# A change to a kernel

A Trainium2 kernel in raw Bass. Each change is traced through the code before it is run; then its result is given, and at the end why.

## The kernel

This version passes the check below. Parts that the changes do not touch are left out, as marked.

~~~python
import math
from contextlib import ExitStack
import concourse.bass as bass
from concourse import mybir
P = 128
F32 = mybir.dt.float32
I32 = mybir.dt.int32
U32 = mybir.dt.uint32
ALU = mybir.AluOpType
ACT = mybir.ActivationFunctionType
AX = mybir.AxisListType
EPS = 1e-5
GT = 4
GS = 4
LC = 7
AHEAD = 4
XF = 3
XP = 5
XR = 9
XW = 3
XY = 6
SCATTER_AT = 11
ADD_AT = 8
CONSTS = 17
FIRST_LIST = 4
LIST_STEP = 4
FINISH_GAP = 3.45
TILE_GAP = 1.75
def plan(NB, NG, NJ, NE):
    done_at = []
    for n in range(NB - 1):
        g = int((NG * GT * P * math.sqrt((NB - 1 - n) / NB) - 1024) // (GT * P))
        done_at.append(NG - 1 - max(g, 0))
    done_at.append(NG - 1)
    finish = []
    for n in range(NB - 1):
        finish.append(max(done_at[n] + 1, AHEAD + math.ceil(FINISH_GAP * n), finish[-1] + 3 if finish else 0))
    finish.append(NG)
    lists = []
    for n in [*range(FIRST_LIST, NB - 2, LIST_STEP), NB - 2]:
        lists.append((n, 2 * (n + 1) - (NE - 1)))
    lists.append((NB - 1, NJ))
    begin, list_of = [], []
    at = 0.0
    for c, (n, upto) in enumerate(lists):
        ready = finish[n] + SCATTER_AT + 2
        for j in range(len(begin), upto):
            at = max(at + (TILE_GAP if at < NG else 1.0), ready)
            begin.append(math.ceil(at))
            list_of.append(c)
    return done_at, finish, lists, begin, list_of
def build(nc, x, src, dst, w_self, w_neigh, b_gnn, gamma, beta, w_r, b_r, w1, b1, w2, b2, out):
    NP, D = x.shape
    NB = NP // P
    NT = src.shape[1]
    NG = NT // GT
    DK = D // P
    NE, _, H = w1.shape
    HK = H // P
    R = D + 2
    NJ = (2 * NP + NE * (P - 1)) // P
    CAP = NP + P
    LC_N = NB // LC
    assert NB % LC == 0 and NG % GS == 0 and NJ <= P and DK == 2 and NE == 8
    done_at, finish, lists, begin, list_of = plan(NB, NG, NJ, NE)
    END = begin[-1] + ADD_AT + 1
    table = nc.dram_tensor("feature_table", [NP, D], F32, kind="Internal").ap()
    rows_tab = nc.dram_tensor("expert_rows", [NE * CAP + P, R], F32, kind="Internal").ap()
    def load_values(engine, row, most, **check):
        return nc.values_load_multi_w_load_instructions(row, engines=[engine], min_val=0, max_val=most, **check)[1]
    unchecked = {"skip_runtime_bounds_check_because": "worked out on the chip from node numbers, within these bounds"}
    with ExitStack() as ctx:
        def sb(name, shape, dt=F32):
            return ctx.enter_context(nc.sbuf_tensor(name, shape, dt))
        def sem(name):
            return ctx.enter_context(nc.semaphore(name))
        bank = [ctx.enter_context(nc.psum_tensor(f"bank{i}", [P, 512], F32)) for i in range(8)]
        turned_b, hidden_b, result_b, sums_b, product_b, small_b = bank[2:8]
        heap = sb("heap", [P, NB * D])
        xs = heap[:, :].rearrange("p (b d) -> p b d", b=NB)
        w2_sb = heap[:, 0:HK * NE * D].rearrange("p (k e d) -> p k e d", k=HK, e=NE)
        behind = HK * NE * D
        w1_of = [heap[:, behind + s * DK * H:behind + (s + 1) * DK * H].rearrange("p (k h) -> p k h", k=DK) for s in range(XW)]
        behind += XW * DK * H
        hid = [heap[:, behind + s * H:behind + (s + 1) * H].rearrange("p (k t) -> p k t", k=HK) for s in range(2)]
# ... lines 86 to 97 left out
        b1_sb = sb("b1_sb", [P, NE, HK])
        b2_sb = sb("b2_sb", [P, NE, D])
# ... lines 100 to 107 left out
        half = sb("half", [P, 2])
        signs = sb("signs", [P, 2])
# ... lines 110 to 130 left out
        xf = [sb(f"xf{s}", [P, D]) for s in range(XF)]
# ... lines 132 to 135 left out
        normal_t = [sb(f"normal_t{s}", [P, DK, P]) for s in range(2)]
# ... lines 137 to 144 left out
        choice = [sb(f"choice{s}", [P, 2, NE]) for s in range(2)]
        both = [sb(f"both{s}", [P, NE]) for s in range(2)]
        lead = [sb(f"lead{s}", [P, 1]) for s in range(2)]
        share = [sb(f"share{s}", [P, 1]) for s in range(2)]
# ... lines 149 to 153 left out
        full_i = sb("full_i", [1, NE], I32)
        fresh = sb("fresh", [1, NE])
        upto = sb("upto", [1, NE + 1])
        handed = sb("handed", [1, NE])
        tile_0 = sb("tile_0", [1, NE + 1])
        tile_d = sb("tile_d", [1, NE])
        reach = sb("reach", [1, NJ, NE])
        list_f = sb("list_f", [1, 2, NJ])
        list_i = sb("list_i", [1, NJ, 2], I32)
        end_i = sb("end_i", [1, NE], I32)
        row = [sb(f"row{s}", [P, R]) for s in range(XR)]
        row_t = [sb(f"row_t{s}", [P, DK, P]) for s in range(2)]
        y_out = [sb(f"y_out{s}", [P, D]) for s in range(XY)]
        small_in, dst_in, src_in, w2_in, b_in = (sem(n) for n in ("small_in", "dst_in", "src_in", "w2_in", "b_in"))
        x_in = [sem(f"x_in{c}") for c in range(LC_N)]
        consts, agg_zero, ring_ones = (sem(n) for n in ("consts", "agg_zero", "ring_ones"))
        var_ready, root_ready, stats_ready, feat_ready = (sem(n) for n in ("var_ready", "root_ready", "stats_ready", "feat_ready"))
# ... lines 171 to 183 left out
                def one(n):
                    return sem(f"{name}_{n}")
                def ring_of(n, depth):
                    return [sem(f"{name}_{n}{s}") for s in range(depth if planned else 1)]
# ... lines 188 to 228 left out
            def slot(self, n, depth):
                return n % depth if self.planned else 0
            def use(self, n, depth):
                return n // depth + 1 if self.planned else n + 1
            def freed(self, n, depth):
                return max(n - depth + 1, 0) if self.planned else n
        main, again = Pass("p", True), Pass("r", False)
        block = ctx.enter_context(nc.Block())
        def nodes(t, b):
            return t[bass.ds(b * P, P), :]
        def in_slot(t):
            return [j for j in range(NJ) if begin[j] == t]
        def stage_in(t, k):
            return [n for n in range(NB) if finish[n] + k == t]
        list_at = {n: c for c, (n, upto_n) in enumerate(lists)}
        @block.sync
        def _(sp):
            def hold(s, v):
                if isinstance(v, int) and v == 0:
                    return
                sp.wait_ge(s, v)
                if not isinstance(v, int):
                    sp.sem_inc(gate_sp, 1)
# ... lines 252 to 272 left out
            def load_nodes(S, n, b):
                s = S.slot(n, XF)
                hold(S.normal, S.freed(n, XF))
                hold(S.x1_out[s], 16 * (S.use(n, XF) - 1))
                sp.dma_start(xf[s][:, :], nodes(x, b)).then_inc(S.node_in[s], 16)
                sp.dma_start(ff[s][:, :], nodes(table, b)).then_inc(S.node_in[s], 16)
            def store_x1(S, n, b):
                s = S.slot(n, XF)
                hold(S.x1_set, n + 1)
                sp.dma_start(nodes(out, b), xf[s][:, :]).then_inc(S.x1_out[s], 16)
            def all_placed(S, n):
                if S.planned:
                    for m in range(max(n - XP + 1, 0), n + 1):
                        sp.wait_ge(S.scattered[m % XP], 32 * (m // XP + 1))
                else:
                    sp.wait_ge(S.scattered[0], 32 * (n + 1))
            def close_lists(S, n_lists):
                sp.wait_ge(S.listed, n_lists)
                for e0 in range(0, NE, 4):
                    ends = load_values(mybir.EngineType.SP, end_i[0:1, e0:e0 + 4], NE * CAP - P, **unchecked)
                    for end in ends:
                        sp.dma_start(rows_tab[bass.ds(end, P), :], empty_row[:, :]).then_inc(S.ends_out, 16)
                sp.wait_ge(S.ends_out, 16 * NE)
            def load_tile(S, j):
                s, w = S.slot(j, XR), S.slot(j, XW)
                hold(S.y_added, 16 * S.freed(j, XR))
                hold(S.hidden, S.freed(j, XW))
                e, = load_values(mybir.EngineType.SP, list_i[0:1, bass.ds(j, 1), 0], NE - 1, **unchecked)
                at, = load_values(mybir.EngineType.SP, list_i[0:1, bass.ds(j, 1), 1], NE * CAP, **unchecked)
                sp.dma_start(row[s][:, :], rows_tab[bass.ds(at, P), :]).then_inc(S.row_in[s], 16)
                for k in range(DK):
                    sp.dma_start(w1_of[w][:, k, :], w1[bass.ds(e, 1), k * P:(k + 1) * P, :].rearrange("o p h -> p (o h)")).then_inc(S.w1_in[w], 16)
            load_nodes(main, 0, NB - 1)
            for k in range(HK):
                sp.dma_start(w2_sb[:, k, :, :], w2[:, k * P:(k + 1) * P, :].rearrange("e p d -> p e d")).then_inc(w2_in, 16)
            sp.dma_start(b1_sb[:, :, :], b1).then_inc(b_in, 16)
            sp.dma_start(b2_sb[:, :, :], b2.broadcast_to([P, NE * D]).rearrange("p (e d) -> p e d", e=NE)).then_inc(b_in, 16)
            seen = -1
            for t in range(END):
                for n in stage_in(t, 2):
                    store_x1(main, n, NB - 1 - n)
                for n in stage_in(t, -2):
                    if n:
                        load_nodes(main, n, NB - 1 - n)
                for j in in_slot(t + 2):
                    c = list_of[j]
                    if c > seen:
                        all_placed(main, lists[c][0])
                        if c == len(lists) - 1:
                            close_lists(main, c + 1)
                        sp.wait_ge(main.listed, c + 1)
                        seen = c
                    load_tile(main, j)
            sp.wait_ge(trash_out, 32)
            n_miss = sp.value_load(missed_i[0:1, 0:1], min_val=0, max_val=2 * NT * P)
            with sp.If(n_miss > 0):
                sp.wait_ge(edges_done, 1)
                load_nodes(again, 0, 0)
                store_x1(again, 0, 0)
                with sp.Fori(1, NB) as n:
                    load_nodes(again, n, n)
                    store_x1(again, n, n)
                all_placed(again, NB - 1)
                close_lists(again, 1)
                load_tile(again, 0)
                with sp.Fori(1, NJ) as j:
                    load_tile(again, j)
        @block.gpsimd
        def _(pool):
            def hold(s, v):
                if isinstance(v, int) and v == 0:
                    return
                pool.wait_ge(s, v)
                if not isinstance(v, int):
                    pool.sem_inc(gate_pool, 1)
# ... lines 348 to 353 left out
            pool.iota(rows_128[:, :], [[P, P]], base=0, channel_multiplier=0, **precise).then_inc(consts, 1)
            pool.memset(half[:, :], 0.5).then_inc(consts, 1)
            pool.memset(signs[:, 0:1], 0.5).then_inc(consts, 1)
            pool.memset(signs[:, 1:2], -0.5).then_inc(consts, 1)
            pool.memset(eps_2[:, :], EPS * EPS).then_inc(consts, 1)
# ... lines 359 to 370 left out
            def gather(t):
                g, q = NG - 1 - t, t % GS
                if t >= GS:
                    pool.wait_ge(summed, t - GS + 1)
                for i in range(GT):
                    k = g * GT + i
                    pool.indirect_dma_start(ring[:, q * GT + i, 0:D], None, table,
                                            bass.IndirectOffsetOnAxis(src_sb[:, k:k + 1], 0)).then_inc(gathered[q], 16)
            def scatter_rows(S, n):
                s = S.slot(n, XP)
                hold(S.second, n + 1)
                hold(S.rows_set, n + 1)
                for c in range(2):
                    pool.indirect_dma_start(rows_tab, bass.IndirectOffsetOnAxis(slot_i[s][:, c:c + 1], 0),
                                            rows[s][:, c, :], None).then_inc(S.scattered[s], 16)
            def x1_stored(S, n):
                if S.planned:
                    for m in range(max(n - XF + 1, 0), n + 1):
                        pool.wait_ge(S.x1_out[m % XF], 16 * (m // XF + 1))
                else:
                    pool.wait_ge(S.x1_out[0], 16 * (n + 1))
            def add_rows(S, j):
                hold(S.y_added, 16 * j)
                hold(S.y_set, j + 1)
                pool.indirect_dma_start(out, bass.IndirectOffsetOnAxis(row[S.slot(j, XR)][:, D + 1:R].bitcast(I32), 0),
                                        y_out[S.slot(j, XY)][:, :], None, compute_op=ALU.add).then_inc(S.y_added, 16)
            pool.wait_ge(src_in, 16)
            pool.wait_ge(table_out, 16 * LC_N)
            pool.wait_ge(ring_ones, 1)
            seen = -1
            for t in range(END):
                if t < NG:
                    gather(t)
                for n in stage_in(t, SCATTER_AT):
                    scatter_rows(main, n)
                for j in in_slot(t - ADD_AT):
                    if list_of[j] > seen:
                        seen = list_of[j]
                        x1_stored(main, lists[seen][0])
                        pool.wait_ge(trash_out, 32)
                    add_rows(main, j)
            pool.wait_ge(main.y_added, 16 * NJ)
            n_miss = pool.value_load(missed_i[0:1, 0:1], min_val=0, max_val=2 * NT * P)
            with pool.If(n_miss > 0):
# ... lines 415 to 420 left out
                                            bass.IndirectOffsetOnAxis(idx[:, 0:1], 0)).then_inc(m_gathered, 16)
                scatter_rows(again, 0)
                with pool.Fori(1, NB) as n:
                    scatter_rows(again, n)
                x1_stored(again, NB - 1)
                add_rows(again, 0)
                with pool.Fori(1, NJ) as j:
                    add_rows(again, j)
                pool.wait_ge(again.y_added, 16 * NJ)
        @block.scalar
        def _(act):
            def hold(s, v):
                if isinstance(v, int) and v == 0:
                    return
                act.wait_ge(s, v)
                if not isinstance(v, int):
                    act.sem_inc(gate_act, 1)
            for c in range(LC_N):
                lo, hi = c * LC, (c + 1) * LC
                act.wait_ge(var_ready, c + 1)
                act.activation(rstd[:, lo:hi], rstd[:, lo:hi], ACT.Sqrt).then_inc(root_ready, 1)
                act.wait_ge(stats_ready, c + 1)
                for b in range(lo, hi):
                    act.activation(xs[:, b, :], xs[:, b, :], ACT.Identity, bias=nmr[:, b:b + 1],
                                   scale=rstd[:, b:b + 1]).then_inc(feat_ready, 1)
            act.wait_ge(consts, CONSTS)
            act.wait_ge(small_in, 16 * 7)
            def copy_sums(S, n):
                hold(S.produced, S.freed(n, 2))
                hold(S.sums_turned, n + 1)
                act.copy(sums_t[S.slot(n, 2)][:, :, :], sums_b[:, :].rearrange("p (k t) -> p k t", k=2 * DK)).then_inc(S.sums_copied, 1)
            def root(S, n):
                s = S.slot(n, 2)
                hold(S.moments, n + 1)
                act.activation(nscale[s][:, :], nmv[s][:, 1:2], ACT.Sqrt, bias=eps_2[:, 0:1], scale=1.0 + EPS).then_inc(S.root, 1)
            def second_row(S, n):
                s = S.slot(n, XP)
                hold(S.normal, n + 1)
                act.copy(rows[s][:, 1, 0:D], rows[s][:, 0, 0:D]).then_inc(S.second, 1)
            def copy_normal(S, n):
                hold(S.routed, S.freed(n, 2))
                hold(S.normal_turned, n + 1)
                for k in range(DK):
                    last = act.activation(normal_t[S.slot(n, 2)][:, k, :], small_b[:, k * P:(k + 1) * P], ACT.Identity,
                                          bias=gb_sb[:, 1, k:k + 1], scale=gb_sb[:, 0, k:k + 1])
                last.then_inc(S.normal_copied, 1)
            def shares(S, n):
                s = S.slot(n, 2)
                hold(S.lead_set, n + 1)
                act.activation(share[s][:, :], lead[s][:, :], ACT.Tanh, scale=0.5).then_inc(S.shared, 1)
            def copy_row(S, j):
                s = S.slot(j, 2)
                hold(S.hidden, S.freed(j, 2))
                hold(S.row_turned, j + 1)
                for k in range(DK):
                    last = act.activation(row_t[s][:, k, :], turned_b[:, k * P:(k + 1) * P], ACT.Identity,
                                          bias=gb_sb[:, 1, k:k + 1], scale=gb_sb[:, 0, k:k + 1])
                last.then_inc(S.row_copied, 1)
            def gelu(S, j):
                s = S.slot(j, 2)
                hold(S.biased, j + 1)
                act.activation(hid[s], hid[s], ACT.Gelu).then_inc(S.gelu, 1)
            for t in range(END):
                for j in in_slot(t):
                    copy_row(main, j)
                for j in in_slot(t - 1):
                    gelu(main, j)
                for n in stage_in(t, 3):
                    copy_normal(main, n)
                for n in stage_in(t, 4):
                    shares(main, n)
                for n in stage_in(t, 1):
                    root(main, n)
                for n in stage_in(t, 2):
                    second_row(main, n)
                for n in stage_in(t, 0):
                    copy_sums(main, n)
            n_miss = act.value_load(missed_i[0:1, 0:1], min_val=0, max_val=2 * NT * P)
            with act.If(n_miss > 0):
                act.wait_ge(edges_done, 1)
                def finish_again(n):
                    copy_sums(again, n)
                    root(again, n)
                    second_row(again, n)
                    copy_normal(again, n)
                    shares(again, n)
                def tile_again(j):
                    copy_row(again, j)
                    gelu(again, j)
                finish_again(0)
                with act.Fori(1, NB) as n:
                    finish_again(n)
                tile_again(0)
                with act.Fori(1, NJ) as j:
                    tile_again(j)
        @block.tensor
        def _(pe):
            def hold(s, v):
                if isinstance(v, int) and v == 0:
                    return
                pe.wait_ge(s, v)
                if not isinstance(v, int):
                    pe.sem_inc(gate_pe, 1)
            pe.sem_inc(m_sum, 1)
            pe.wait_ge(consts, CONSTS)
            pe.wait_ge(base_ready, 1)
            pe.matmul(product_b[:, 0:NG], ones[0:1, :], base_f, start=True, stop=True).then_inc(base_bc, 1)
            pe.wait_ge(miss_sum, 1)
            pe.matmul(small_b[0:1, 0:1], n_missed[:, 0:1], ones[:, 0:1], start=True, stop=True).then_inc(miss_bc, 1)
            pe.wait_ge(small_in, 16 * 7)
            pe.wait_ge(ring_ones, 1)
            def turn(to, rows_of):
                for k in range(DK):
                    last = pe.transpose(to[:, k * P:(k + 1) * P], rows_of[:, k * P:(k + 1) * P], ident[:, :])
                return last
# ... lines 536 to 556 left out
            def product(S, n):
                t = sums_t[S.slot(n, 2)]
                hold(S.sums_copied, n + 1)
                hold(S.x1_set, S.freed(n, 1))
                for k in range(DK):
                    pe.matmul(product_b[:, D:2 * D], t[:, k, :], wn_sb[:, k, :], start=(k == 0), stop=(k == DK - 1))
                for k in range(DK):
                    pe.matmul(product_b[:, 0:D], t[:, DK + k, :], ws_sb[:, k, :], start=(k == 0), stop=False)
                pe.matmul(product_b[:, 0:D], ones[0:1, :], bg_sb[:, :], start=False, stop=True).then_inc(S.produced, 1)
            def turn_normal(S, n):
                hold(S.normal, n + 1)
                hold(S.acc_set, S.freed(n, 1))
                if S.planned and n - 1 in list_at:
                    pe.wait_ge(S.c_list, 12 * list_at[n - 1] + 1)
                turn(small_b, rows[S.slot(n, XP)][:, 0, :]).then_inc(S.normal_turned, 1)
            def router(S, n):
                hold(S.normal_copied, n + 1)
                for k in range(DK):
                    last = pe.matmul(small_b[:, D:D + NE], normal_t[S.slot(n, 2)][:, k, :], wr_sb[:, k, :],
                                     start=(k == 0), stop=(k == DK - 1))
                last.then_inc(S.routed, 1)
            def place(S, n):
                hold(S.chosen, n + 1)
                pe.matmul(small_b[:, D + 16:D + 16 + NE], upper[:, :], both[S.slot(n, 2)][:, :], start=True, stop=False)
                pe.matmul(small_b[:, D + 16:D + 16 + NE], ones[:, :], placed_so_far[:, :], start=False, stop=True).then_inc(S.placed, 1)
            def count(S, c, n):
                pe.wait_ge(S.acc_set, n + 1)
                if c:
                    pe.wait_ge(S.listed, c)
                pe.matmul(small_b[0:1, D + 32:D + 32 + NE], ones[:, 0:1], placed_so_far[:, :], start=True, stop=True).then_inc(S.counted, 1)
            def turn_row(S, j):
                hold(S.row_in[S.slot(j, XR)], 16 * S.use(j, XR))
                hold(S.row_copied, S.freed(j, 1))
                turn(turned_b, row[S.slot(j, XR)]).then_inc(S.row_turned, 1)
            def hidden(S, j):
                w = S.slot(j, XW)
                hold(S.row_copied, j + 1)
                hold(S.w1_in[w], 16 * DK * S.use(j, XW))
                hold(S.biased, S.freed(j, 1))
                for c in range(HK):
                    for k in range(DK):
                        last = pe.matmul(hidden_b[:, c * P:(c + 1) * P], w1_of[w][:, k, c * P:(c + 1) * P],
                                         row_t[S.slot(j, 2)][:, k, :], start=(k == 0), stop=(k == DK - 1))
                last.then_inc(S.hidden, 1)
            def results(S, j):
                s = S.slot(j, 2)
                hold(S.gelu, j + 1)
                hold(S.c_y, S.freed(j, 1))
                e, = load_values(mybir.EngineType.PE, list_i[0:1, bass.ds(j, 1), 0], NE - 1, **unchecked)
                for k in range(HK):
                    last = pe.matmul(result_b[:, 0:D], hid[s][:, k, :],
                                     w2_sb[:, k, bass.ds(e, 1), :].rearrange("p o d -> p (o d)"), start=(k == 0), stop=(k == HK - 1))
                last.then_inc(S.result, 1)
            for t in range(END):
                for j in in_slot(t):
                    turn_row(main, j)
                for j in in_slot(t - 1):
                    hidden(main, j)
                for n in stage_in(t, 6):
                    if n in list_at:
                        count(main, list_at[n], n)
                for n in stage_in(t, 5):
                    place(main, n)
                for n in stage_in(t, 4):
                    router(main, n)
                for n in stage_in(t, 3):
                    turn_normal(main, n)
                for n in stage_in(t, 1):
                    product(main, n)
                for j in in_slot(t - 2):
                    if j == 0:
                        pe.wait_ge(w2_in, 16 * HK)
                    results(main, j)
                for n in stage_in(t, 0):
# ... lines 631 to 635 left out
            with pe.If(n_miss > 0):
                with pe.Fori(0, NT) as t:
                    pe.wait_ge(m_gathered, 16 * (t + 1))
                    pe.sem_inc(gate_pe, 1)
                    with pe.Fori(0, NB) as w:
                        pe.wait_ge(m_hot, NB * t + w + 1)
                        pe.wait_ge(m_add, NB * t + w + 1)
                        pe.matmul(bank[0][:, 0:D + 1], onehot[:, 0, 0, :], ring[:, 0, :],
                                  start=True, stop=True).then_inc(m_sum, 1)
                pe.wait_ge(edges_done, 1)
                def finish_again(n):
                    turn_sums(again, n, n)
                    product(again, n)
                    turn_normal(again, n)
                    router(again, n)
                    place(again, n)
                def tile_again(j):
                    turn_row(again, j)
                    hidden(again, j)
                    results(again, j)
                finish_again(0)
                with pe.Fori(1, NB) as n:
                    finish_again(n)
                count(again, 0, NB - 1)
                pe.wait_ge(again.listed, 1)
                tile_again(0)
                with pe.Fori(1, NJ) as j:
                    tile_again(j)
        @block.vector
        def _(dve):
            def hold(s, v):
                if isinstance(v, int) and v == 0:
                    return
                dve.wait_ge(s, v)
                if not isinstance(v, int):
                    dve.sem_inc(gate_dve, 1)
            links = [0]
            def link(ins):
                links[0] += 1
                ins.then_inc(chain, 1)
                dve.wait_ge(chain, links[0])
            def linker(s, first, count):
                done = [0]
                def after(ins):
                    done[0] += 1
                    assert done[0] <= count
                    ins.then_inc(s, 1)
                    hold(s, first + done[0])
                return after
# ... lines 685 to 739 left out
            def one_hots(t):
                g, q = NG - 1 - t, t % GS
                if t >= GS:
                    dve.wait_ge(summed, t - GS + 1)
                dve.tensor_tensor(onehot[:, q, :, :], iota[:, :].unsqueeze(1).broadcast_to([P, GT, P]),
                                  target[:, g * GT:(g + 1) * GT].unsqueeze(2).broadcast_to([P, GT, P]),
                                  ALU.is_equal).then_inc(hot_ready, 1)
# ... lines 747 to 756 left out
            def degrees(S, n, b):
                s = S.slot(n, 2)
                after = linker(S.c_degree, 2 * n, 2)
                if S.planned:
                    dve.wait_ge(added, min(finish[n] + 1, NG))
                else:
                    dve.tensor_copy(sums_again, agg[:, bass.ds(b, 1), 0:D].rearrange("p o d -> p (o d)")).then_inc(S.sums_set, 1)
                after(dve.tensor_scalar(ninv[s][:, :], agg[:, bass.ds(b, 1), D], 1.0, None, ALU.max))
                after(dve.reciprocal(ninv[s][:, :], ninv[s][:, :]))
            def x1_sums(S, n):
                s, s2 = S.slot(n, XF), S.slot(n, 2)
                after = linker(S.c_sum, 2 * n, 2)
                hold(S.produced, n + 1)
                after(dve.scalar_tensor_tensor(out=xf[s][:, :], in0=product_b[:, D:2 * D], scalar=ninv[s2][:, 0:1], in1=xf[s][:, :],
                                               op0=ALU.mult, op1=ALU.add))
                dve.tensor_tensor(xf[s][:, :], xf[s][:, :], product_b[:, 0:D], ALU.add).then_inc(S.x1_set, 1)
                hold(S.x1_set, n + 1)
                after(dve.bn_stats(nstats[s2][:, :], xf[s][:, :]))
                dve.bn_aggr(nmv[s2][:, :], nstats[s2][:, :]).then_inc(S.moments, 1)
            def normal(S, n):
                s, s2, p = S.slot(n, XF), S.slot(n, 2), S.slot(n, XP)
                after = linker(S.c_scale, n, 1)
                hold(S.root, n + 1)
                after(dve.reciprocal(nscale[s2][:, :], nscale[s2][:, :]))
                hold(S.scattered[p], 32 * (S.use(n, XP) - 1))
                dve.tensor_scalar(rows[p][:, 0, 0:D], xf[s][:, :], nmv[s2][:, 0:1], nscale[s2][:, 0:1],
                                  ALU.subtract, ALU.mult).then_inc(S.normal, 1)
            def choose(S, n):
                s = S.slot(n, 2)
                after = linker(S.c_choose, 5 * n, 5)
                hold(S.routed, n + 1)
                after(dve.tensor_tensor(logits[s][:, :], small_b[:, D:D + NE], br_sb[:, :], ALU.add))
                after(dve.max(top[s][:, :], logits[s][:, :]))
                dve.tensor_tensor(lead[s][:, :], top[s][:, 0:1], top[s][:, 1:2], ALU.subtract).then_inc(S.lead_set, 1)
                after(dve.max_index(top_i[s][:, :], top[s][:, :], logits[s][:, :]))
                after(dve.tensor_copy(top_f[s][:, :], top_i[s][:, 0:2]))
                after(dve.tensor_tensor(choice[s][:, :, :], iota[:, 0:NE].unsqueeze(1).broadcast_to([P, 2, NE]),
                                        top_f[s][:, :].unsqueeze(2).broadcast_to([P, 2, NE]), ALU.is_equal))
                dve.tensor_tensor(both[s][:, :], choice[s][:, 0, :], choice[s][:, 1, :], ALU.add).then_inc(S.chosen, 1)
            def slots(S, n, b):
                s, s2 = S.slot(n, XP), S.slot(n, 2)
                after = linker(S.c_place, 3 * n, 3)
                hold(S.placed, n + 1)
                after(dve.tensor_tensor(places[:, :], small_b[:, D + 16:D + 16 + NE], caps[:, 0:NE], ALU.add))
                after(dve.tensor_tensor(chosen_place[:, :, :], choice[s2][:, :, :],
                                        places[:, :].unsqueeze(1).broadcast_to([P, 2, NE]), ALU.mult))
                dve.tensor_tensor(placed_so_far[:, :], placed_so_far[:, :], both[s2][:, :], ALU.add).then_inc(S.acc_set, 1)
                after(dve.tensor_reduce(slot_f[:, :], chosen_place[:, :, :], AX.X, ALU.add))
                dve.tensor_copy(slot_i[s][:, :], slot_f[:, :])
                dve.tensor_copy(rows[s][:, :, D + 1].bitcast(I32), node_i[:, bass.ds(b, 1)].broadcast_to([P, 2]))
                hold(S.shared, n + 1)
                dve.scalar_tensor_tensor(out=rows[s][:, :, D], in0=signs[:, :], scalar=share[s2][:, 0:1], in1=half[:, :],
                                         op0=ALU.mult, op1=ALU.add).then_inc(S.rows_set, 1)
            def hand_out(S, c, first, upto_n, whole):
                k = upto_n - first
                after = linker(S.c_list, 12 * c, 12)
                dve.wait_ge(S.counted, c + 1)
                counts = small_b[0:1, D + 32:D + 32 + NE]
                if whole:
                    dve.tensor_tensor(end_i[:, :], counts, caps[0:1, 0:NE], ALU.add)
                    after(dve.tensor_scalar(full_i[:, :], counts, float(P - 1), None, ALU.add))
                else:
                    after(dve.tensor_copy(full_i[:, :], counts))
                after(dve.tensor_scalar(full_i[:, :], full_i[:, :], 7, None, ALU.arith_shift_right))
                after(dve.tensor_tensor(fresh[:, :], full_i[:, :], handed[:, :], ALU.subtract))
                after(dve.tensor_tensor_scan(upto[:, 1:], ones[0:1, 0:NE], fresh[:, :], 0.0, ALU.mult, ALU.add))
                after(dve.tensor_scalar(upto[:, 1:], upto[:, 1:], float(k), None, ALU.min))
                after(dve.tensor_tensor(fresh[:, :], handed[:, :], upto[:, 0:NE], ALU.subtract))
                dve.tensor_tensor(handed[:, :], fresh[:, :], upto[:, 1:], ALU.add)
                dve.tensor_copy(tile_0[:, NE:], caps[0:1, NE:])
                after(dve.scalar_tensor_tensor(out=tile_0[:, 0:NE], in0=fresh[:, :], scalar=float(P), in1=caps[0:1, 0:NE],
                                               op0=ALU.mult, op1=ALU.add))
                dve.tensor_tensor(tile_d[:, :], tile_0[:, 1:], tile_0[:, 0:NE], ALU.subtract)
                after(dve.tensor_tensor(reach[:, 0:k, :], iota[0:1, 0:k].unsqueeze(2).broadcast_to([1, k, NE]),
                                        upto[:, 1:].unsqueeze(1).broadcast_to([1, k, NE]), ALU.is_ge))
                after(dve.tensor_reduce(list_f[:, 0, 0:k], reach[:, 0:k, :], AX.X, ALU.add))
                dve.tensor_scalar(list_i[:, first:upto_n, 0], list_f[:, 0, 0:k], float(NE - 1), None, ALU.min)
                after(dve.tensor_tensor(reach[:, 0:k, :], reach[:, 0:k, :], tile_d[:, :].unsqueeze(1).broadcast_to([1, k, NE]), ALU.mult))
                after(dve.tensor_reduce(list_f[:, 1, 0:k], reach[:, 0:k, :], AX.X, ALU.add))
                after(dve.scalar_tensor_tensor(out=list_f[:, 1, 0:k], in0=rows_128[:, 0:k], scalar=tile_0[:, 0:1], in1=list_f[:, 1, 0:k],
                                               op0=ALU.add, op1=ALU.add))
                dve.tensor_scalar(list_i[:, first:upto_n, 1], list_f[:, 1, 0:k], float(NE * CAP), None, ALU.min).then_inc(S.listed, 1)
            def expert(j):
                return load_values(mybir.EngineType.DVE, list_i[0:1, bass.ds(j, 1), 0], NE - 1, **unchecked)[0]
            def hidden_bias(S, j, e):
                hold(S.result, S.freed(j, 2))
                hold(S.hidden, j + 1)
                dve.tensor_tensor(hid[S.slot(j, 2)], hidden_b[:, :].rearrange("p (k t) -> p k t", k=HK),
                                  b1_sb[:, bass.ds(e, 1), :].rearrange("p o k -> p (o k)").unsqueeze(2).broadcast_to([P, HK, P]),
                                  ALU.add).then_inc(S.biased, 1)
            def weighted(S, j, e):
                y = y_out[S.slot(j, XY)]
                after = linker(S.c_y, j, 1)
                hold(S.y_added, 16 * S.freed(j, XY))
                hold(S.result, j + 1)
                after(dve.tensor_tensor(y[:, :], result_b[:, 0:D], b2_sb[:, bass.ds(e, 1), :].rearrange("p o d -> p (o d)"),
                                        ALU.add))
                dve.tensor_scalar(y[:, :], y[:, :], row[S.slot(j, XR)][:, D:D + 1], None, ALU.mult).then_inc(S.y_set, 1)
            one_hots(0)
            one_hots(1)
            of_tile = {}
            for t in range(END):
                if t < NG:
                    if t % GS == 0:
                        g = NG - 1 - t
# ... lines 862 to 866 left out
                for j in in_slot(t - 1):
                    if j == 0:
                        dve.wait_ge(b_in, 32)
                    dve.wait_ge(main.listed, list_of[j] + 1)
                    of_tile[j] = expert(j)
                    hidden_bias(main, j, of_tile[j])
                for n in stage_in(t, 6):
                    if n in list_at:
                        c = list_at[n]
                        hand_out(main, c, lists[c - 1][1] if c else 0, lists[c][1], c == len(lists) - 1)
                for n in stage_in(t, 5):
                    slots(main, n, NB - 1 - n)
                for n in stage_in(t, 4):
                    choose(main, n)
                for n in stage_in(t, 1):
                    x1_sums(main, n)
                for j in in_slot(t - 2):
                    weighted(main, j, of_tile.pop(j))
                if t < NG:
                    add_sums(t, blocks[GS - 1 - t % GS])
                for n in stage_in(t, 0):
                    degrees(main, n, NB - 1 - n)
            n_miss = dve.value_load(missed_i[0:1, 0:1], min_val=0, max_val=2 * NT * P)
            with dve.If(n_miss > 0):
                dve.wait_ge(main.y_added, 16 * NJ)
                with dve.Fori(0, NT) as t:
                    with dve.Fori(0, NB) as w:
# ... lines 894 to 900 left out
                        a = agg[:, bass.ds(w, 1), :].rearrange("p o d -> p (o d)")
                        dve.tensor_tensor(a, a, bank[0][:, 0:D + 1], ALU.add).then_inc(m_add, 1)
                        dve.wait_ge(m_add, NB * t + w + 2)
                dve.memset(placed_so_far[:, :], 0.0)
                dve.memset(handed[:, :], 0.0).then_inc(edges_done, 1)
                dve.wait_ge(edges_done, 1)
                def finish_again(n):
                    degrees(again, n, n)
                    x1_sums(again, n)
                    normal(again, n)
                    choose(again, n)
                    slots(again, n, n)
                def tile_again(j):
                    e = expert(j)
                    hidden_bias(again, j, e)
                    weighted(again, j, e)
                finish_again(0)
                with dve.Fori(1, NB) as n:
                    finish_again(n)
                hand_out(again, 0, 0, NJ, True)
                dve.wait_ge(again.listed, 1)
                tile_again(0)
                with dve.Fori(1, NJ) as j:
                    tile_again(j)
def kernel(x, src, dst, L0_gnn_W_self, L0_gnn_W_neigh, L0_gnn_b, L0_ffn_gamma, L0_ffn_beta, L0_ffn_Wr, L0_ffn_br,
           L0_ffn_W1, L0_ffn_b1, L0_ffn_W2, L0_ffn_b2):
    import numpy as np
    import concourse.bacc as bacc
    from concourse.bass_utils import run_bass_kernel_spmd
    n, d = x.shape
    lc = LC * P
    n_pad = -(-n // lc) * lc
    e_pad = -(-len(src) // (P * GT * GS)) * (P * GT * GS)
    def columns(a, fill):
        whole = np.full(e_pad, fill, a.dtype)
        whole[:len(a)] = a
        return np.ascontiguousarray(whole.reshape(-1, P).T)
    x_pad = np.zeros((n_pad, d), x.dtype)
    x_pad[:n] = x
    arrays = {
        "x": x_pad, "src": columns(np.asarray(src), 0), "dst": columns(np.asarray(dst), n_pad - 1),
        "w_self": L0_gnn_W_self, "w_neigh": L0_gnn_W_neigh, "b_gnn": np.reshape(L0_gnn_b, (1, -1)),
        "gamma": np.reshape(L0_ffn_gamma, (-1, P)).T, "beta": np.reshape(L0_ffn_beta, (-1, P)).T,
        "w_r": L0_ffn_Wr, "b_r": np.reshape(L0_ffn_br, (1, -1)),
        "w1": L0_ffn_W1, "b1": np.reshape(L0_ffn_b1, (len(L0_ffn_b1), -1, P)).transpose(2, 0, 1), "w2": L0_ffn_W2, "b2": np.reshape(L0_ffn_b2, (1, -1)),
    }
    nc = bacc.Bacc("TRN2", target_bir_lowering=False, num_devices=1)
    feeds, args = {}, {}
    for name, a in arrays.items():
        a = np.ascontiguousarray(a)
        feeds[f"in_{name}"] = a
        args[name] = nc.dram_tensor(f"in_{name}", a.shape, mybir.dt.from_np(a.dtype), kind="ExternalInput").ap()
    out = nc.dram_tensor("out", (n_pad + P, d), F32, kind="ExternalOutput").ap()
    build(nc, out=out, **args)
    got = run_bass_kernel_spmd(nc, [feeds], core_ids=[0]).results[0]["out"]
    return got[:n]
~~~

## The check

Each version is built for the chip and then run in the instruction-level simulator with its race detector on. The run must end, and the outputs must be finite and agree with the reference within bounds. A version can fail by a data race, a semaphore race, a deadlock, NaN or inf, wrong values, a read of memory that it has not written, or a refusal by the build. The simulator fills memory that was never written with NaN and refuses most reads of bytes that still belong to an earlier tile.

## Change 1, to the kernel above

~~~diff
--- before.py
+++ after.py
@@ -21,34 +21,39 @@
 XY = 6
 SCATTER_AT = 11
 ADD_AT = 8
+LATE_SCATTER_AT = 7
+LATE_ADD_AT = 5
 CONSTS = 17
 FIRST_LIST = 4
 LIST_STEP = 4
 FINISH_GAP = 3.45
 TILE_GAP = 1.75
-def plan(NB, NG, NJ, NE):
+def plan(NB, NG, NE):
     done_at = []
     for n in range(NB - 1):
         g = int((NG * GT * P * math.sqrt((NB - 1 - n) / NB) - 1024) // (GT * P))
         done_at.append(NG - 1 - max(g, 0))
     done_at.append(NG - 1)
-    finish = []
+    finish, scatter = [], []
     for n in range(NB - 1):
         finish.append(max(done_at[n] + 1, AHEAD + math.ceil(FINISH_GAP * n), finish[-1] + 3 if finish else 0))
+        scatter.append(finish[n] + (SCATTER_AT if n < NB - 4 else LATE_SCATTER_AT))
     finish.append(NG)
     lists = []
-    for n in [*range(FIRST_LIST, NB - 2, LIST_STEP), NB - 2]:
+    for n in [*range(FIRST_LIST, NB - 3, LIST_STEP), NB - 3]:
         lists.append((n, 2 * (n + 1) - (NE - 1)))
-    lists.append((NB - 1, NJ))
-    begin, list_of = [], []
+    lists.append((NB - 2, 2 * (NB - 1) + NE * (P - 1) // P))
+    begin, add, list_of = [], [], []
     at = 0.0
     for c, (n, upto) in enumerate(lists):
-        ready = finish[n] + SCATTER_AT + 2
+        ready = scatter[n] + 2
+        late = c >= len(lists) - 3
         for j in range(len(begin), upto):
-            at = max(at + (TILE_GAP if at < NG else 1.0), ready)
+            at = max(at + (1.0 if late else TILE_GAP), ready)
             begin.append(math.ceil(at))
+            add.append(max(begin[-1] + (LATE_ADD_AT if late else ADD_AT), add[-1] if add else 0))
             list_of.append(c)
-    return done_at, finish, lists, begin, list_of
+    return done_at, finish, scatter, lists, begin, add, list_of
 def build(nc, x, src, dst, w_self, w_neigh, b_gnn, gamma, beta, w_r, b_r, w1, b1, w2, b2, out):
     NP, D = x.shape
     NB = NP // P
@@ -58,12 +63,14 @@
     NE, _, H = w1.shape
     HK = H // P
     R = D + 2
-    NJ = (2 * NP + NE * (P - 1)) // P
+    NJ_ALL = (2 * NP + NE * (P - 1)) // P
     CAP = NP + P
     LC_N = NB // LC
-    assert NB % LC == 0 and NG % GS == 0 and NJ <= P and DK == 2 and NE == 8
-    done_at, finish, lists, begin, list_of = plan(NB, NG, NJ, NE)
-    END = begin[-1] + ADD_AT + 1
+    assert NB % LC == 0 and NG % GS == 0 and NJ_ALL <= P and DK == 2 and NE == 8
+    done_at, finish, scatter, lists, begin, add, list_of = plan(NB, NG, NE)
+    NJ = len(begin)
+    DENSE = NG + 4
+    END = max(add[-1] + 1, DENSE + NE + 1)
     table = nc.dram_tensor("feature_table", [NP, D], F32, kind="Internal").ap()
     rows_tab = nc.dram_tensor("expert_rows", [NE * CAP + P, R], F32, kind="Internal").ap()
     def load_values(engine, row, most, **check):
@@ -157,10 +164,12 @@
         handed = sb("handed", [1, NE])
         tile_0 = sb("tile_0", [1, NE + 1])
         tile_d = sb("tile_d", [1, NE])
-        reach = sb("reach", [1, NJ, NE])
-        list_f = sb("list_f", [1, 2, NJ])
-        list_i = sb("list_i", [1, NJ, 2], I32)
+        reach = sb("reach", [1, NJ_ALL, NE])
+        list_f = sb("list_f", [1, 2, NJ_ALL])
+        list_i = sb("list_i", [1, NJ_ALL, 2], I32)
         end_i = sb("end_i", [1, NE], I32)
+        spread = [sb(f"spread{c}", [P, NE]) for c in range(2)]
+        two_shares = sb("two_shares", [P, 2])
         row = [sb(f"row{s}", [P, R]) for s in range(XR)]
         row_t = [sb(f"row_t{s}", [P, DK, P]) for s in range(2)]
         y_out = [sb(f"y_out{s}", [P, D]) for s in range(XY)]
@@ -233,6 +242,9 @@
             def freed(self, n, depth):
                 return max(n - depth + 1, 0) if self.planned else n
         main, again = Pass("p", True), Pass("r", False)
+        d_hidden, d_biased, d_gelu, d_result, d_sum, d_share, d_out = (
+            sem(n) for n in ("d_hidden", "d_biased", "d_gelu", "d_result", "d_sum", "d_share", "d_out"))
+        LAST = NB - 1
         block = ctx.enter_context(nc.Block())
         def nodes(t, b):
             return t[bass.ds(b * P, P), :]
@@ -240,6 +252,10 @@
             return [j for j in range(NJ) if begin[j] == t]
         def stage_in(t, k):
             return [n for n in range(NB) if finish[n] + k == t]
+        def routed_in(t, k):
+            return [n for n in stage_in(t, k) if n < LAST]
+        def dense_in(t):
+            return [e for e in range(NE) if DENSE + e == t]
         list_at = {n: c for c, (n, upto_n) in enumerate(lists)}
         @block.sync
         def _(sp):
@@ -293,6 +309,12 @@
                     for end in ends:
                         sp.dma_start(rows_tab[bass.ds(end, P), :], empty_row[:, :]).then_inc(S.ends_out, 16)
                 sp.wait_ge(S.ends_out, 16 * NE)
+            def load_w1(e):
+                w = (NJ + e) % XW
+                hold(main.hidden, min(NJ + e - XW + 1, NJ))
+                hold(d_hidden, max(e - XW + 1, 0))
+                for k in range(DK):
+                    sp.dma_start(w1_of[w][:, k, :], w1[e, k * P:(k + 1) * P, :]).then_inc(main.w1_in[w], 16)
             def load_tile(S, j):
                 s, w = S.slot(j, XR), S.slot(j, XW)
                 hold(S.y_added, 16 * S.freed(j, XR))
@@ -309,7 +331,7 @@
             sp.dma_start(b2_sb[:, :, :], b2.broadcast_to([P, NE * D]).rearrange("p (e d) -> p e d", e=NE)).then_inc(b_in, 16)
             seen = -1
             for t in range(END):
-                for n in stage_in(t, 2):
+                for n in routed_in(t, 2):
                     store_x1(main, n, NB - 1 - n)
                 for n in stage_in(t, -2):
                     if n:
@@ -323,7 +345,12 @@
                         sp.wait_ge(main.listed, c + 1)
                         seen = c
                     load_tile(main, j)
+            for e in range(NE):
+                load_w1(e)
+            sp.wait_ge(d_sum, 2 * NE)
+            sp.dma_start(nodes(out, 0), xf[LAST % XF][:, :]).then_inc(d_out, 16)
             sp.wait_ge(trash_out, 32)
+            sp.wait_ge(d_out, 16)
             n_miss = sp.value_load(missed_i[0:1, 0:1], min_val=0, max_val=2 * NT * P)
             with sp.If(n_miss > 0):
                 sp.wait_ge(edges_done, 1)
@@ -335,7 +362,7 @@
                 all_placed(again, NB - 1)
                 close_lists(again, 1)
                 load_tile(again, 0)
-                with sp.Fori(1, NJ) as j:
+                with sp.Fori(1, NJ_ALL) as j:
                     load_tile(again, j)
         @block.gpsimd
         def _(pool):
@@ -401,9 +428,10 @@
             for t in range(END):
                 if t < NG:
                     gather(t)
-                for n in stage_in(t, SCATTER_AT):
-                    scatter_rows(main, n)
-                for j in in_slot(t - ADD_AT):
+                for n in range(LAST):
+                    if scatter[n] == t:
+                        scatter_rows(main, n)
+                for j in [j for j in range(NJ) if add[j] == t]:
                     if list_of[j] > seen:
                         seen = list_of[j]
                         x1_stored(main, lists[seen][0])
@@ -424,9 +452,9 @@
                     scatter_rows(again, n)
                 x1_stored(again, NB - 1)
                 add_rows(again, 0)
-                with pool.Fori(1, NJ) as j:
+                with pool.Fori(1, NJ_ALL) as j:
                     add_rows(again, j)
-                pool.wait_ge(again.y_added, 16 * NJ)
+                pool.wait_ge(again.y_added, 16 * NJ_ALL)
         @block.scalar
         def _(act):
             def hold(s, v):
@@ -480,6 +508,9 @@
                 s = S.slot(j, 2)
                 hold(S.biased, j + 1)
                 act.activation(hid[s], hid[s], ACT.Gelu).then_inc(S.gelu, 1)
+            def dense_gelu(e):
+                act.wait_ge(d_biased, e + 1)
+                act.activation(hid[e % 2], hid[e % 2], ACT.Gelu).then_inc(d_gelu, 1)
             for t in range(END):
                 for j in in_slot(t):
                     copy_row(main, j)
@@ -489,9 +520,11 @@
                     copy_normal(main, n)
                 for n in stage_in(t, 4):
                     shares(main, n)
+                for e in dense_in(t):
+                    dense_gelu(e)
                 for n in stage_in(t, 1):
                     root(main, n)
-                for n in stage_in(t, 2):
+                for n in routed_in(t, 2):
                     second_row(main, n)
                 for n in stage_in(t, 0):
                     copy_sums(main, n)
@@ -511,7 +544,7 @@
                 with act.Fori(1, NB) as n:
                     finish_again(n)
                 tile_again(0)
-                with act.Fori(1, NJ) as j:
+                with act.Fori(1, NJ_ALL) as j:
                     tile_again(j)
         @block.tensor
         def _(pe):
@@ -607,6 +640,30 @@
                     last = pe.matmul(result_b[:, 0:D], hid[s][:, k, :],
                                      w2_sb[:, k, bass.ds(e, 1), :].rearrange("p o d -> p (o d)"), start=(k == 0), stop=(k == HK - 1))
                 last.then_inc(S.result, 1)
+            dense_hidden_b, dense_result_b = (hidden_b, bank[0]), (result_b, bank[1])
+            def dense_hidden(e):
+                w = (NJ + e) % XW
+                if e == 0:
+                    pe.wait_ge(main.normal_copied, NB)
+                    pe.wait_ge(main.biased, NJ)
+                pe.wait_ge(main.w1_in[w], 16 * DK * ((NJ + e) // XW + 1))
+                if e >= 2:
+                    pe.wait_ge(d_biased, e - 1)
+                for c in range(HK):
+                    for k in range(DK):
+                        last = pe.matmul(dense_hidden_b[e % 2][:, c * P:(c + 1) * P], w1_of[w][:, k, c * P:(c + 1) * P],
+                                         normal_t[LAST % 2][:, k, :], start=(k == 0), stop=(k == DK - 1))
+                last.then_inc(d_hidden, 1)
+            def dense_result(e):
+                pe.wait_ge(d_gelu, e + 1)
+                if e == 0:
+                    pe.wait_ge(main.c_y, NJ)
+                if e >= 2:
+                    pe.wait_ge(d_sum, 2 * (e - 1))
+                for k in range(HK):
+                    last = pe.matmul(dense_result_b[e % 2][:, 0:D], hid[e % 2][:, k, :], w2_sb[:, k, e, :],
+                                     start=(k == 0), stop=(k == HK - 1))
+                last.then_inc(d_result, 1)
             for t in range(END):
                 for j in in_slot(t):
                     turn_row(main, j)
@@ -615,10 +672,14 @@
                 for n in stage_in(t, 6):
                     if n in list_at:
                         count(main, list_at[n], n)
-                for n in stage_in(t, 5):
+                for n in routed_in(t, 5):
                     place(main, n)
                 for n in stage_in(t, 4):
                     router(main, n)
+                for e in dense_in(t):
+                    dense_hidden(e)
+                for e in dense_in(t - 1):
+                    dense_result(e)
                 for n in stage_in(t, 3):
                     turn_normal(main, n)
                 for n in stage_in(t, 1):
@@ -659,7 +720,7 @@
                 count(again, 0, NB - 1)
                 pe.wait_ge(again.listed, 1)
                 tile_again(0)
-                with pe.Fori(1, NJ) as j:
+                with pe.Fori(1, NJ_ALL) as j:
                     tile_again(j)
         @block.vector
         def _(dve):
@@ -852,6 +913,35 @@
                 after(dve.tensor_tensor(y[:, :], result_b[:, 0:D], b2_sb[:, bass.ds(e, 1), :].rearrange("p o d -> p (o d)"),
                                         ALU.add))
                 dve.tensor_scalar(y[:, :], y[:, :], row[S.slot(j, XR)][:, D:D + 1], None, ALU.mult).then_inc(S.y_set, 1)
+            dense_hidden_b, dense_result_b = (hidden_b, bank[0]), (result_b, bank[1])
+            def dense_shares():
+                s = LAST % 2
+                dve.wait_ge(main.chosen, NB)
+                dve.wait_ge(main.shared, NB)
+                after = linker(d_share, 0, 3)
+                after(dve.scalar_tensor_tensor(out=two_shares[:, :], in0=signs[:, :], scalar=share[s][:, 0:1], in1=half[:, :],
+                                               op0=ALU.mult, op1=ALU.add))
+                after(dve.tensor_scalar(spread[0][:, :], choice[s][:, 0, :], two_shares[:, 0:1], None, ALU.mult))
+                after(dve.scalar_tensor_tensor(out=spread[1][:, :], in0=choice[s][:, 1, :], scalar=two_shares[:, 1:2],
+                                               in1=spread[0][:, :], op0=ALU.mult, op1=ALU.add))
+            def dense_bias(e):
+                if e == 0:
+                    dve.wait_ge(main.result, NJ)
+                if e >= 2:
+                    dve.wait_ge(d_result, e - 1)
+                dve.wait_ge(d_hidden, e + 1)
+                dve.tensor_tensor(hid[e % 2], dense_hidden_b[e % 2][:, :].rearrange("p (k t) -> p k t", k=HK),
+                                  b1_sb[:, e, :].unsqueeze(2).broadcast_to([P, HK, P]), ALU.add).then_inc(d_biased, 1)
+            def dense_sum(e):
+                y = xf[LAST % XF][:, :]
+                if e:
+                    dve.wait_ge(d_sum, 2 * e)
+                dve.scalar_tensor_tensor(out=y, in0=b2_sb[:, e, :], scalar=spread[1][:, e:e + 1], in1=y,
+                                         op0=ALU.mult, op1=ALU.add).then_inc(d_sum, 1)
+                dve.wait_ge(d_sum, 2 * e + 1)
+                dve.wait_ge(d_result, e + 1)
+                dve.scalar_tensor_tensor(out=y, in0=dense_result_b[e % 2][:, 0:D], scalar=spread[1][:, e:e + 1], in1=y,
+                                         op0=ALU.mult, op1=ALU.add).then_inc(d_sum, 1)
             one_hots(0)
             one_hots(1)
             of_tile = {}
@@ -874,10 +964,16 @@
                     if n in list_at:
                         c = list_at[n]
                         hand_out(main, c, lists[c - 1][1] if c else 0, lists[c][1], c == len(lists) - 1)
-                for n in stage_in(t, 5):
+                for n in routed_in(t, 5):
                     slots(main, n, NB - 1 - n)
                 for n in stage_in(t, 4):
                     choose(main, n)
+                for e in dense_in(t):
+                    dense_bias(e)
+                    if e == 0:
+                        dense_shares()
+                for e in dense_in(t - 1):
+                    dense_sum(e)
                 for n in stage_in(t, 1):
                     x1_sums(main, n)
                 for j in in_slot(t - 2):
@@ -917,10 +1013,10 @@
                 finish_again(0)
                 with dve.Fori(1, NB) as n:
                     finish_again(n)
-                hand_out(again, 0, 0, NJ, True)
+                hand_out(again, 0, 0, NJ_ALL, True)
                 dve.wait_ge(again.listed, 1)
                 tile_again(0)
-                with dve.Fori(1, NJ) as j:
+                with dve.Fori(1, NJ_ALL) as j:
                     tile_again(j)
 def kernel(x, src, dst, L0_gnn_W_self, L0_gnn_W_neigh, L0_gnn_b, L0_ffn_gamma, L0_ffn_beta, L0_ffn_Wr, L0_ffn_br,
            L0_ffn_W1, L0_ffn_b1, L0_ffn_W2, L0_ffn_b2):
~~~

### Trace

1. Hunks in order.
 - `plan`: drops NJ, returns `scatter` and `add`; the lists end at NB-2 and the last three run at gap 1.0.
 - `build`: `NJ = len(begin)`, `NJ_ALL`, `DENSE = NG + 4`, new END.
 - SBUF: `reach`, `list_f`, `list_i` sized by NJ_ALL; `spread` x2 and `two_shares` added.
 - Seven semaphores `d_*`, plus `LAST`, `routed_in`, `dense_in`.
 - SP: `load_w1` into `w1_of`; store of `xf[LAST % XF]` to `out` block 0.
 - Pool: scatter and add follow the plan arrays.
 - ACT: `dense_gelu` on `hid`; no `second_row` for LAST.
 - PE: `dense_hidden` (hidden_b, bank[0]), `dense_result` (result_b, bank[1]); no `place` for LAST.
 - DVE: `dense_shares`, `dense_bias`, `dense_sum`; no `slots` for LAST.
 - Repeat pass: loops to NJ_ALL.

2. Tile counts. Blocks 1..NB-1 hand out 2(NB-1)*128 rows to 8 experts, so at most 2(NB-1) + floor(8*127/128) = 2(NB-1)+7 tiles. The new bound is exactly that. Earlier lists use 2(n+1)-7 full tiles, the guaranteed floor. The last list has k = 16, as the old last list had. `list_i` covers the repeat pass's NJ_ALL. Counts agree.

3. Is `end_i` still written and closed? `whole` is true for c = len-1, now n = NB-2. `close_lists` runs after `all_placed(main, NB-2)` and `listed`. No scatter for LAST follows, so the closing empty rows are not overwritten. Every loaded tile is scattered, closed or the trash rows filled from `empty_row`.

4. `small_b` after the whole list. `turn_normal(LAST)` waits `c_list >= 12*(len-1)+1`. In the whole branch the unlinked `end_i` read comes before the linked `full_i` on DVE, whose queue the Trainium skill (PSUM page) calls strict FIFO. PE additionally waits `acc_set` NB-1. The kernel already leans on a later DVE increment covering earlier DVE work: `slot_i` is published by `rows_set`. The linked ops still number 12.

5. Could the dense waits close a cycle? `dense_hidden(0)` at t = NG+4 waits `main.biased` NJ. On DVE `dense_bias(0)` waits `main.result` NJ, and PE issues `results` after the dense calls within an iteration. If begin[-1]+2 were NG+5, PE at NG+5 would sit in `dense_result(0)` (waiting d_gelu, which needs dense_bias, which needs result NJ) ahead of `results(NJ-1)`: a deadlock. The requirement is begin[-1] <= NG+2. NB and NG are not printed, so they have to be estimated.

6. Estimate. NB is a multiple of 7. With H = 512 the heap must hold 8192+3072+1024 = 12288 columns, so NB*256 >= 12288 together with the assert NJ_ALL <= P gives NB = 49 or 56. FINISH_GAP puts n = 47 at 4+163 = 167. With NG = 196 (about 100000 edges), done_at[47]+1 = 170, which fits that tuning. NB = 49, NG = 196 is taken as the likely case.

7. `begin` by hand for that case. Lists n = 4,8,..,44,46,47.
 - n=4: ready 31, 3 tiles. n=8: 45..57.25. n=12: 59. n=16: 73..85.25. n=20: 87. n=24: 101. n=28: 115. n=32: 129. n=36: 143..155.25. n=40: 157..169.25.
 - Late, gap 1.0: n=44 (tiles 75..82) 170.25..177.25. n=46 (finish 163, scatter 170, ready 172; 83..86) 178.25..181.25. n=47 (finish 170, scatter 177, ready 179; 87..102) 182.25..197.25.
 So NJ = 103, begin[102] = 198 = NG+2, DENSE = 200. The condition holds with nothing to spare.

8. Iteration t = 200.
 - PE: router(48); dense_hidden(0) with biased 103 (DVE t=199), normal_copied 49 and w1_in; then results(102), whose gelu is ACT t=199 and whose c_y 102 is DVE t=199 or earlier.
 - DVE: choose(48), dense_bias(0) (result 103, d_hidden 1), dense_shares (shared 49), weighted(102).
 - ACT: shares(48) precedes dense_gelu(0).
 - t=201: PE dense_hidden(1), then dense_result(0) with c_y 103 from DVE t=200. DVE dense_bias(1), then dense_sum(0).
 All edges point backwards; no cycle.

9. `w1_of` slots. e=0: w = 103%3 = 1, hold main.hidden 101 (tile 100 was the last user). Slot 1 had tiles 1,4..100, 34 uses; the wait is 32*(34+1). e=3 holds d_hidden 1, slot 1 again, wait 32*36. Each reload follows PE's previous wait on that semaphore. SP loads these after its loop, and that loop waits on nothing dense.

10. Faster adds. Tile 74 begins 170 and adds at 178; tile 75 is clamped to 178. SP at t=177 for tile 83 waits y_added for tile 74, so it stalls until pool's t=178. Pool there needs summed >= 175 and y_set(74), neither behind SP. weighted(80) at DVE t=178 needs the same add; also no cycle. The scatter at finish+7 follows `slots` at +5; `all_placed(47)` is reached on SP only at t=181.

11. Banks. dense_hidden(1) writes bank[0], dense_result(1) bank[1]. Did DVE finish the edge sums there? `degrees(LAST)` waits `added` >= min(NG+1, NG) = NG before the chain leading to normal_copied NB, which PE awaits. (`add_sums`, `group` and `turn_sums` are left out.) Reuse: hidden banks wait d_biased e-1, result banks wait d_sum 2(e-1); e=2 waits 1 and 2, e=7 waits 6 and 12. Both name the right predecessor. Chunks of `dense_hidden` are consecutive start/stop groups, which the Trainium skill's PSUM page permits in one bank.

12. `hid`: e=0,1 are covered by result NJ; e>=2 waits d_result e-1. `normal_t[LAST % 2]` has no later writer in the main pass.

13. Values. `two_shares` is 0.5±0.5*tanh(lead/2), the row-share formula. `spread[1]` adds both choices and is linked through d_share 3. `dense_sum` adds spread*b2 and spread*result onto x1 in `xf`; each step waits its own previous d_sum. One PSUM tensor input per op, so legal. b_in and w2_in were awaited at tile 0.

14. Output block 0. SP waits d_sum 16 = 2*8, then stores, then waits d_out. Scattered rows name only blocks >= 1 or trash, so no add touches block 0. LAST never increments x1_out, and `x1_stored` goes only to NB-2. Earlier adds already overlapped stores of other blocks. END = max(204, 209) lets dense_sum(7) run at t=208.

15. Repeat pass. DVE reaches it after every dense op, edges_done gates SP, ACT and PE's `finish_again`, and SP awaited d_out. Growth in SBUF is under 1 KiB; seven more semaphores look harmless.

16. Weighing. No fault found. The riskiest access is the dense block's wait for `main.biased`/`main.result` NJ at DENSE; it closes because `results(102)` is issued at t = 200, before `dense_result(0)` at t = 201. That margin rests on estimated sizes; with other sizes a deadlock would come first. The forecast is a pass.

Verdict before the run: it passes the check (chance of passing: 82 in 100).

### Result

The version passed the check. It also gave the right result on a Trainium2 chip.

## Why change 1 passed

A near version deadlocked:

~~~text
DeadlockException: Deadlock detected!
simulate(): machine quiescent with 8 timeline(s) still parked — deadlock:
  Core 0: PL waits for an instruction of its own.
  The program has branches, so an instruction said to be still to come may never run.
  Core 0: PL is stuck at I-6189 (EventSemaphore, just before kernel.py:422): p_y_added (Sem173) is 1184 and must be >= 1200. PL I-6192 (DMACopy, kernel.py:422) would add 16, but comes 2 instructions after this wait, on the same engine; 28 more instructions would add to it.
[cut]
~~~

From that version to this one:

~~~diff
--- before.py
+++ after.py
@@ -52,5 +52,5 @@
             at = max(at + (1.0 if late else TILE_GAP), ready)
             begin.append(math.ceil(at))
-            add.append(begin[-1] + (LATE_ADD_AT if late else ADD_AT))
+            add.append(max(begin[-1] + (LATE_ADD_AT if late else ADD_AT), add[-1] if add else 0))
             list_of.append(c)
     return done_at, finish, scatter, lists, begin, add, list_of
~~~

`add_rows(S, j)` begins with `hold(S.y_added, 16 * j)`. Only `add_rows` itself increments that semaphore, and Pool runs its stream in order, so Pool must issue the adds in rising j. This rule comes from the code.

The change puts this order at risk. Early tiles add at `ADD_AT` = 8 slots after `begin`, and late ones at `LATE_ADD_AT` = 5. The first late list is n = 44. It starts at tile 75, because list n = 40 ends at 2 * 41 - 7 = 75. Tiles 74 and 75 begin one slot apart, so the plain sums put tile 75's add two slots before tile 74's.

The near version does exactly that. Pool waits for `p_y_added` >= 1200 = 16 * 75 and has 1184 = 16 * 74. The `DMACopy` that would add 16 stands "2 instructions after this wait, on the same engine": by the code it is tile 75's own add, and tile 74's comes later still. That one and the "28 more" make 29, which is tiles 74 to 102.

The passing line, `max(begin[-1] + ..., add[-1] if add else 0)`, keeps `add` from falling. Equal slots are issued in j order by `for j in [j for j in range(NJ) if add[j] == t]`.

The trace in hindsight. The forecast was right. Step 10 met the deciding place ("tile 75 is clamped"), but treated it as a stall and did not say that the hold on `y_added` requires the clamp.

Step 7 holds for the sizes it assumes: tile 74 begins at ceil(169.25) = 170, tile 75 at ceil(170.25) = 171, and tile 102 at 198 = NG+2, with no slot to spare.

Step 6 guessed the sizes. The message confirms NB = 49 and NJ = 103; NG = 196 stays an estimate. Step 11 leaned on left-out lines.

To carry over. When a change gives some items of a planned schedule a shorter delay, compare the planned slots across the border between the two delays. If each item waits for a count that only earlier items on the same in-order engine raise, the slots must never fall.
